# A change to a kernel

A Trainium2 kernel in raw Bass. Each change is traced through the code before it is run; then its result is given, and at the end why.

## The inputs

From the reference program:

~~~python
kernel_name = 'mk_decoder_preln_d1_seqx_r4_0616a1'
~~~

The reference program's inputs, by name, type and shape:

~~~text
x: float32 [32, 128, 512]
ctx_2048: float32 [32, 128, 512]
L0_attn_Wq: float32 [512, 512]
L0_attn_Wk: float32 [512, 512]
L0_attn_Wv: float32 [512, 512]
L0_attn_Wo: float32 [512, 512]
L0_attn_lq1: float32 [16]
L0_attn_lk1: float32 [16]
L0_attn_lq2: float32 [16]
L0_attn_lk2: float32 [16]
L0_xattn_Wq: float32 [128, 128]
L0_xattn_bq: float32 [128]
L0_xattn_Wk: float32 [128, 128]
L0_xattn_bk: float32 [128]
L0_xattn_Wv: float32 [128, 128]
L0_xattn_bv: float32 [128]
L0_xattn_Wo: float32 [128, 128]
L0_xattn_bo: float32 [128]
L0_ffn_gate_w: float32 [512, 32]
L0_ffn_w_gate: float32 [32, 512, 352]
L0_ffn_w_up: float32 [32, 512, 352]
L0_ffn_w_down: float32 [32, 352, 512]
L0_ffn_sw_gate: float32 [512, 704]
L0_ffn_sw_up: float32 [512, 704]
L0_ffn_sw_down: float32 [704, 512]
~~~

## The kernel

This version passes the check below. Parts that the changes do not touch are left out, as marked.

~~~python
import itertools
import math
import numpy as np
import concourse.bass as bass
from concourse import mybir
from contextlib import ExitStack
NB = 32
BLK = 256
NBLK = 127
ROOM = 4096
NROW = 32 * ROOM
LAMBDA_INIT = 0.8 - 0.6 * math.exp(-0.3 * 12)
BIG = 3.0e38
C_ID, C_TRI, C_ONE, C_SEL, C_COS, C_SIN, C_MSK, C_AB, C_BI = 0, 128, 256, 384, 512, 1024, 1536, 1664, 1667
C_BA = C_BI + 1
C_END = C_BA + 32
C_N = C_END + 1
# ... lines 18 to 24 stand in the diff
NTOK = NB * 128
FAR = 1.0e6
f32, f32r, bf16, i32 = mybir.dt.float32, mybir.dt.float32r, mybir.dt.bfloat16, mybir.dt.int32
ALU, ACT, AX = mybir.AluOpType, mybir.ActivationFunctionType, mybir.AxisListType
def drain(g):
    for _ in g:
        pass
def rest(n):
    for _ in range(n):
# ... lines 34 to 40 stand in the diff
        do("tops", m)
        if u == 0:
            do("load_x", b + 3)
            do("evict_v", b)
            do("copy_o", b - 2)
            do("wo", b - 2)
        if u == 1:
            do("q", b + 1)
        if u == 2:
            do("k", b + 1)
        if u == 3:
            do("v", b + 1)
        do("exps", m)
        do("weigh", m - 1)
        do("values", m - 2)
        do("turned", m - 1)
        do("copy_aw", m - 1)
        do("scaled", m - 2)
        if u == 0:
            do("turn_x", b + 1)
            do("copy_x", b + 1)
        if u == 1:
            do("add_x", b - 2)
            do("store_x", b - 2)
            do("square", b - 1)
        if u == 2:
            do("evict_q", b + 1)
            do("mean_square", b - 1)
            do("rms", b - 1)
            do("stats", b + 2)
        if u == 3:
            do("evict_k", b + 1)
# ... lines 73 to 142 stand in the diff
         [("s", n, s, NBLK + 2 + s) for n in range(PRE, NB) for s in range(2)])
N = len(ITEMS)
class Counts:
    def __init__(self):
        self.last = {}
        self.load, self.turn, self.out, self.row = {}, {}, {}, {}
        self.loaded, self.turned_by, self.outs = [], [], []
        y, rows, self.y = 0, 0, {}
        for n, (kind, a, i, k) in enumerate(ITEMS):
            self.last[k] = n
            if i == 0:
                self.loaded.append(n)
            self.load[n] = len(self.loaded) - 1
            if kind == "m" or i == 0:
                self.turned_by.append(n)
            self.turn[n] = len(self.turned_by) - 1
# ... lines 159 to 171 left out
        self.sums = []
        for a in range(PRE, NB):
            self.sums.append(a)
            if a - PRE < PRE:
                self.sums.append(a - PRE)
        self.sum = {a: c for c, a in enumerate(self.sums)}
    def load_free(self, f):
        n = self.loaded[f - NX]
        if ITEMS[n][0] == "s":
            return self.turn[n] + 1, 0
        return self.turn[n + 1] + 1, self.row[n + 1] + 1
# ... lines 183 to 251 left out
p_bo p_xT p_q p_k p_v p_s p_aw p_pv p_oT p_wo p_r p_vx p_tp p_nt p_at p_av p_su p_rc p_wx p_x3 p_g p_rk
p_cnt p_acr p_pl p_x p_gu p_h p_y
a_le a_xT a_qA a_vA a_e a_awT a_sq a_oT a_nt a_nm a_ng a_rc a_hi a_vh a_px a_ox a_x3 a_sg a_xt a_si a_ht a_sp
v_idb v_one v_lam v_bo v_pad v_na v_nx v_n3 v_xn v_qB v_kT v_nm v_nb v_cc v_aw v_o v_ms v_on v_x1 v_t
v_top v_r16 v_on2 v_x2 v_rt v_m v_si v_tab v_pl v_wr v_xt v_h v_ht v_y v_sp v_sum v_end
l_mh l_z l_vh l_pad l_na l_nx l_n3 l_tt l_ms l_lo l_tk""".split()
def build(nc, I, out):
    top = ExitStack()
    with top:
        def sb(stack, name, shape, dt=f32):
            return stack.enter_context(nc.sbuf_tensor(name, shape, dt))
        S = {n: top.enter_context(nc.semaphore("s_" + n)) for n in SIGNALS}
        XS = nc.dram_tensor("xs_sorted", (NROW, 512), f32, kind="Internal").ap()
        XE = nc.dram_tensor("xs_beside", (NROW, RE), f32, kind="Internal").ap()
        ps = top.enter_context(nc.psum_tensor("ps", [128, 8 * 512], f32))
        def bank(i, a=0, b=512):
            return ps[:, i * 512 + a:i * 512 + b]
        X1 = nc.dram_tensor("x_attended", (NB, 128, 512), f32, kind="Internal").ap()
        XN = nc.dram_tensor("x_normed", (NB, 128, 512), f32, kind="Internal").ap()
        AC = [nc.dram_tensor("sum_%d" % q, (NTOK + 128, 512), f32, kind="Internal").ap() for q in range(2)]
        KQ = nc.dram_tensor("kq_parts", (2, 2, 2, 128, 512), f32, kind="Internal").ap()
        CST = sb(top, "CST", [128, C_N])
        ident = CST[:, C_ID:C_ID + 128]
        mh = sb(top, "mh", [128, 16])
        zt = sb(top, "zt", [128, 1024])
        SI = sb(top, "SI", [128, NB, 8], i32)
        SV = sb(top, "SV", [128, 32])
        RM = sb(top, "RM", [128, 2, 32])
# ... lines 280 to 284 left out
        ox = sb(ax, "ox", [128, 512])
        rc = sb(ax, "rc", [128, 16, 32])
        on2 = sb(ax, "on2", [128, 2, 2, 512])
        x3 = sb(ax, "x3", [128, 2, 512])
# ... lines 289 to 291 left out
        XB = sb(ax, "XB", [128, NXB, 512])
# ... lines 293 to 332 left out
        xm = sb(ax, "xm", [128, 512])
        sX = sb(ax, "sX", [128, 2])
        sY = sb(ax, "sY", [128, 2])
# ... lines 336 to 341 left out
        R16 = sb(ax, "R16", [128, 2, 16])
        bo = sb(ax, "bo", [128, 1])
        G = sb(ax, "G", [128, 10])
# ... lines 345 to 347 left out
        LM = sb(ax, "LM", [128, 34])
# ... lines 349 to 385 left out
        block = top.enter_context(nc.Block())
        @block.tensor
        def _(pe):
            def turn(src, bk):
                for c in range(4):
                    m = pe.transpose(bank(bk, 128 * c, 128 * c + 128), src(c), ident)
                return m
# ... lines 393 to 397 left out
            def scores(m):
                b, u = divmod(m, 4)
# ... lines 400 to 419 left out
            def turn_x(b):
                pe.wait_ge(S["v_xn"], b + 1)
                bank0("a_xT", b + 1)
                turn(lambda c: xn[:, 128 * c:128 * c + 128], 0).then_inc(S["p_xT"], 1)
# ... lines 424 to 445 left out
            def turned(m):
                pe.wait_ge(S["v_aw"], m + 1)
                bank0("a_awT", m + 1)
                turn(lambda c: aw[:, c, :], 0).then_inc(S["p_aw"], 1)
            def values(m):
                b, u = divmod(m, 4)
# ... lines 452 to 463 left out
            def turn_o(b):
# ... lines 465 to 467 left out
                turn(lambda c: on[:, 128 * c:128 * c + 128], 0).then_inc(S["p_oT"], 1)
# ... lines 469 to 480 left out
            def top(n):
                b, r = divmod(n, 16)
# ... lines 483 to 491 left out
            def maxima(b, hh):
                g = 2 * b + hh
# ... lines 494 to 498 left out
            def score(n):
                g, r = divmod(n, 8)
# ... lines 501 to 511 left out
            def apply(g, sc):
                b, hh = divmod(g, 2)
# ... lines 514 to 520 left out
                for j in range(4):
                    e = pe.matmul(ps[32 * j:32 * j + 32, 7 * 512:8 * 512], vh[:, b % 2, sc, 4 * hh + j, :],
# ... lines 523 to 525 left out
            def last(b, hh):
                apply(2 * b + hh, 3)
            def rotate(b, kq, pm):
                if kq == 0:
                    pe.wait_ge(S["d_c%d" % (b % 2)], 16 * (b // 2 + 1))
                else:
                    pe.wait_ge(S["a_nm"], b + 1)
                bank0("v_t", 4 * b + 2 * kq + pm + 1)
                pe.matmul(bank(0), WX[:, 2 * kq + pm, :], xm[:, :] if kq else cx[:, b % 2, :], start=True, stop=True
                          ).then_inc(S["p_r"], 1)
            def keys_of(b, i):
                bank0("a_vh", 2 * b + i + 1)
                for j in range(2):
                    e = pe.matmul(bank(0, 256 * j, 256 * j + 256), cx[:, b % 2, 256 * i + 128 * j:256 * i + 128 * j + 128],
                                  WV[:, :], start=True, stop=True)
                e.then_inc(S["p_vx"], 1)
            def sums(b, hh):
# ... lines 543 to 552 stand in the diff
                bank0("v_on2", g + 1)
                turn(lambda c: rc[:, 4 * c:4 * c + 4, :], 0).then_inc(S["p_rc"], 1)
            def join(b):
                pe.wait_ge(S["v_on2"], 2 * b + 2)
                bank0("v_x2", b + 1)
                for hh in range(2):
                    e = pe.matmul(bank(0), WO[:, hh, :], on2[:, b % 2, hh, :], start=(hh == 0), stop=(hh == 1))
                e.then_inc(S["p_wx"], 1)
            def turn_g(b):
                pe.wait_ge(S["a_ng"], b + 1)
                bank0("a_x3", b + 1)
                turn(lambda c: x3[:, b % 2, c:512:4], 0).then_inc(S["p_x3"], 1)
            def gate(b):
                pe.wait_ge(S["a_x3"], b + 1)
                bank0("v_rt", 15 * b + 2)
# ... lines 568 to 570 left out
            def rank(b):
                pe.wait_ge(S["v_m"], b + 1)
                if b == 0:
                    pe.wait_ge(S["v_pad"], 1)
                bank0("v_rt", 15 * b + 13)
                pe.matmul(bank(0, 0, 32), CST[:, C_TRI:C_TRI + 128], M[:, :], start=True, stop=False)
                pe.matmul(bank(0, 0, 32), CST[:, C_ONE:C_ONE + 128], RM[:, b % 2, :],
                          start=False, stop=True).then_inc(S["p_rk"], 1)
            def cross_step(name, b, *at):
                steps = {"top": top, "score": score, "maxima": maxima, "last": last, "rotate": rotate,
                         "keys_of": keys_of, "sums": sums, "shares": shares, "join": join, "turn_g": turn_g, "gate": gate,
                         "rank": rank}
                if name in steps and 0 <= b < (16 * NB if name in ("score", "top") else NB):
                    steps[name](b, *at)
            pe.wait_ge(S["d_cst"], 16)
            pe.wait_ge(S["d_w"], 192)
# ... lines 587 to 593 stand in the diff
            cross_part(cross_step)
            pe.wait_ge(S["v_end"], 1)
            pe.wait_ge(S["a_px"], 16 * NB)
            def three(out_, lh, rh, first, last):
                pe.matmul(out_, lh(0), rh(0), start=first, stop=False)
                pe.matmul(out_, lh(0), rh(1), start=False, stop=False)
                return pe.matmul(out_, lh(1), rh(0), start=False, stop=last)
            def s1(n):
                kind, a, i, k = ITEMS[n]
                if kind == "s" and i == 1:
                    return
                t, f = C.turn[n], C.load[n]
                q = t % 2
                rows = XI[:, f % NX, i, :]
# ... lines 608 to 614 left out
            def s2(n):
                kind, a, i, k = ITEMS[n]
                q, xq = n % 2, C.turn[n] % 2
                pe.wait_ge(S["v_xt"], C.turn[n] + 1)
# ... lines 619 to 651 left out
            def table():
                pe.wait_ge(S["v_xt"], 1)
                pe.matmul(bank(0, 0, 32), CST[:, C_ONE:C_ONE + 128], RM[:, NB % 2, :],
# ... lines 655 to 659 left out
            def places():
                pe.wait_ge(S["v_pl"], 2)
                pe.wait_ge(S["v_xt"], 2)
                pe.matmul(bank(1, 0, 256), CST[:, C_ONE:C_ONE + 128], dg[:, :, :],
# ... lines 664 to 669 left out
        def _(act):
# ... lines 671 to 675 left out
            def evict_q(b):
# ... lines 677 to 679 left out
                act.activation(qA[:, b % 2, :, :], bank(5), ACT.Copy, scale=CST[:, C_AB:C_AB + 1]).then_inc(S["a_qA"], 1)
# ... lines 681 to 685 left out
            def exps(m):
# ... lines 687 to 690 left out
                sums = ps[:, 512 * (1 + 2 * d):512 * (3 + 2 * d)].rearrange("p (h k) -> p h k", k=128)
                for h in range(8):
                    e = act.activation(PA[:, d, h, :], sums[:, h, :], ACT.Exp, bias=nb4[:, d, h:h + 1], scale=0.25,
# ... lines 694 to 715 left out
                    {"copy_x": copy_x, "evict_q": evict_q, "evict_v": evict_v, "square": square, "copy_o": copy_o}[name](n)
            def maxima(b, hh):
                g = 2 * b + hh
                act.wait_ge(S["p_nt"], g + 1)
                if g:
                    act.wait_ge(S["d_nt"], 32 * g)
                else:
                    act.wait_ge(S["d_w"], 192)
                act.activation(NT[:, :], ps[0:4, 0:512], ACT.Copy).then_inc(S["a_nt"], 1)
            def score(n):
                act.wait_ge(S["p_at"], n + 1)
                if n >= 4:
                    act.wait_ge(S["p_av"], (n - 4) // 2 + 1)
                act.activation(PX[:, n % 4, :, :], ps[:, 5 * 512:7 * 512], ACT.Exp, scale=0.25).then_inc(S["a_px"], 1)
            def norm_m(b):
# ... lines 731 to 737 stand in the diff
                act.wait_ge(S["l_n3"], 3 * b + 3)
# ... lines 739 to 745 stand in the diff
                if b >= 2:
                    act.wait_ge(S["d_hl%d" % kq], 16 * (b - 1))
                act.activation(HI[:, b % 2, kq, :], T1[:, kq, 0, :], ACT.Copy).then_inc(S["a_hi"], 1)
            def keys_of(b, i):
                act.wait_ge(S["p_vx"], 2 * b + i + 1)
                if b == 0:
                    act.wait_ge(S["l_vh"], 2)
                if b >= 2:
                    act.wait_ge(S["p_av"], 8 * (b - 1))
                act.activation(vh[:, b % 2, 2 * i:2 * i + 2, :, 0:16].rearrange("p s h d -> p (s h) d"),
                               bank(0).rearrange("p (s h) -> p s h", h=32)[:, :, 0:16],
                               ACT.Copy).then_inc(S["a_vh"], 1)
            def copy_v(b, hh):
                g = 2 * b + hh
                act.wait_ge(S["p_av"], 4 * g + 4)
                if g:
                    act.wait_ge(S["v_on2"], g)
                act.activation(ox[:, :], bank(7), ACT.Copy).then_inc(S["a_ox"], 1)
            def expand(b, hh):
                g = 2 * b + hh
                act.wait_ge(S["v_r16"], g + 1)
                if g:
                    act.wait_ge(S["p_rc"], g)
                act.activation(rc[:, :, :], R16[:, hh, :].unsqueeze(2).broadcast_to([128, 16, 32]), ACT.Copy
                               ).then_inc(S["a_rc"], 1)
            def turn_g(b):
                act.wait_ge(S["p_x3"], b + 1)
# ... lines 773 to 789 stand in the diff
            def split(k):
                q = k % 2
                act.wait_ge(S["d_wt%d" % q], 64 * (k // 2 + 1))
                if k >= 2:
                    act.wait_ge(S["p_gu"], C.last[k - 2] + 1)
                for w in range(2):
                    for c in range(0, 4, 2):
                        act.activation(WG[q][:, 0, w, c:c + 2, :], WL[:, q, w, c:c + 2, :],
                                       ACT.Copy).then_inc(S["a_sp"], 1)
                        yield
                        yield
                if k >= 2:
                    act.wait_ge(S["p_y"], C.last[k - 2] + 1)
                for r, c0, c1 in ((128, 0, 2), (96, 2, 3)):
                    act.activation(WD[q][0:r, 0, c0:c1, :], DL[0:r, q, c0:c1, :], ACT.Copy).then_inc(S["a_sp"], 1)
                    yield
                    yield
            def s1(n):
# ... lines 808 to 810 left out
                t = C.turn[n]
# ... lines 812 to 829 left out
            def s4(n):
                kind, a, i, k = ITEMS[n]
                if n in C.out and kind == "s":
                    o = C.out[n]
                    act.wait_ge(S["v_y"], C.y[n])
                    act.dma_start(AC[1][128 * a:128 * a + 128, :], YO[:, o % NO, :]).then_inc(S["d_e%d" % o], 16)
            second_part(none, split, none, s1, s2, s3, s4, none, none)
        @block.vector
        def _(dve):
            def statistics(src, which, first, b):
                s, m = st6[:, which, :], mv[:, which, :]
                dve.bn_stats(s, src).then_inc(S[first], 1)
                dve.wait_ge(S[first], 2 * b + 1)
                dve.bn_aggr(m, s).then_inc(S[first], 1)
            def normed(src, dst, stats, last, final, b):
                dve.wait_ge(S[last], 3 * b + 3)
                dve.tensor_scalar(dst, src, stats[:, 0:1], stats[:, 1:2], ALU.subtract, ALU.mult).then_inc(S[final], 1)
            def stats(b):
                dve.wait_ge(S["d_x%d" % (b % NXB)], 16 * (b // NXB + 1))
                if b:
                    dve.wait_ge(S["v_xn"], b)
                statistics(XB[:, b % NXB, :], 0, "v_na", b)
            def norm_x(b):
                if b:
                    dve.wait_ge(S["p_xT"], b)
                normed(XB[:, b % NXB, :], xn[:, :], sA, "l_na", "v_xn", b)
            def tops(m):
# ... lines 857 to 860 left out
                sums = ps[:, 512 * (1 + 2 * d):512 * (3 + 2 * d)].rearrange("p (h k) -> p h k", k=128)
                dve.tensor_reduce(nm[:, :], sums, AX.X, ALU.max, negate=True).then_inc(S["v_nm"], 1)
# ... lines 863 to 866 left out
            def evict_q(b):
# ... lines 868 to 870 left out
                dve.tensor_scalar(qB[:, b % 2, :, :], bank(5), CST[:, C_AB + 1:C_AB + 2], None,
# ... lines 872 to 877 left out
            def weigh(m):
# ... lines 879 to 881 left out
                dve.reciprocal(RS[:, u, :], s2).then_inc(S["v_cc"], 1)
                dve.reciprocal(R1[:, u, :], s1).then_inc(S["v_cc"], 1)
# ... lines 884 to 896 left out
            def scaled(m):
                b, u = divmod(m, 4)
# ... lines 899 to 908 left out
            def mean_square(b):
# ... lines 910 to 912 left out
                dve.tensor_reduce(MS[:, :], SQ[:, :, :], AX.X, ALU.add).then_inc(S["v_ms"], 1)
# ... lines 914 to 917 left out
            def add_x(b):
                x = XB[:, b % NXB, :]
                dve.wait_ge(S["p_wo"], b + 1)
                dve.tensor_tensor(x, bank(6), x, ALU.add).then_inc(S["v_x1"], 1)
            def self_step(name, n):
                if name in ("tops", "weigh", "scaled"):
                    if 0 <= n < 4 * NB:
                        {"tops": tops, "weigh": weigh, "scaled": scaled}[name](n)
                elif name in ("stats", "norm_x", "evict_q", "evict_k", "mean_square", "norm_o", "add_x") and 0 <= n < NB:
                    {"stats": stats, "norm_x": norm_x, "evict_q": evict_q, "evict_k": evict_k,
                     "mean_square": mean_square, "norm_o": norm_o, "add_x": add_x}[name](n)
            def top(n):
                b, r = divmod(n, 16)
                g, p, qc = n // 8, r // 4 % 2, r % 4
                dve.wait_ge(S["p_tp"], n + 1)
                if r % 8 == 0 and g >= 2:
                    dve.wait_ge(S["p_nt"], g - 1)
                bk = 1 + 2 * (n % 2)
# ... lines 936 to 943 stand in the diff
            def stats_g(b):
# ... lines 945 to 951 stand in the diff
                if pm == 0 and b:
                    dve.wait_ge(S["l_lo"], 2 * b + kq - 1)
                dve.scalar_tensor_tensor(out=T1[:, kq, pm, :], in0=bank(0), scalar=BX[:, w:w + 1],
# ... lines 955 to 968 stand in the diff
            def gate(b):
                r0 = 15 * b
# ... lines 971 to 990 stand in the diff
                dve.match_replace(LM2[:, :], m8[:, :], LM[:, :], -BIG).then_inc(S["v_rt"], 1)
                dve.wait_ge(S["v_rt"], r0 + 9)
                if b:
                    dve.wait_ge(S["p_rk"], b)
                dve.tensor_scalar(M[:, :], LM2[:, 0:32], -BIG, None, ALU.is_equal).then_inc(S["v_m"], 1)
                dve.wait_ge(S["v_m"], b + 1)
                dve.tensor_tensor(RM[:, 1 - d, :], RM[:, d, :], M[:, :], ALU.add)
            def weights(b):
                d, r0 = b % 2, 15 * b
                dve.wait_ge(S["a_sg"], b + 1)
                dve.tensor_scalar(SG[:, :], SG[:, :], 1.0, None, ALU.add).then_inc(S["v_rt"], 1)
                dve.wait_ge(S["v_rt"], r0 + 10)
                dve.reciprocal(SG[:, :], SG[:, :]).then_inc(S["v_rt"], 1)
                dve.wait_ge(S["v_rt"], r0 + 11)
# ... lines 1005 to 1007 left out
                dve.reciprocal(SM[:, :], SM[:, :]).then_inc(S["v_si"], 1)
                dve.wait_ge(S["v_si"], 3 * b + 2)
                if b >= 2:
                    dve.wait_ge(S["d_sc%d" % d], 192 * (b // 2))
                dve.tensor_scalar(e3[:, d, X_SG:X_SG + 32], SG[:, :], SM[:, 0:1], None, ALU.mult).then_inc(S["v_rt"], 1)
            def rank(b):
                d, r0 = b % 2, 15 * b
                dve.wait_ge(S["p_rk"], b + 1)
                dve.tensor_tensor(SV[:, :], bank(0, 0, 32), CST[:, C_BA:C_BA + 32],
                                  ALU.add).then_inc(S["v_rt"], 1)
                dve.wait_ge(S["v_rt"], r0 + 13)
                dve.tensor_tensor(e3[:, d, X_SV:X_SV + 32], SV[:, :], M[:, :], ALU.mult).then_inc(S["v_rt"], 1)
                dve.tensor_scalar(e3[:, d, X_TOK:X_TOK + 1], CST[:, C_BI:C_BI + 1], float(128 * b), None, ALU.add)
                dve.wait_ge(S["v_rt"], r0 + 14)
                dve.max(S8[:, :], e3[:, d, X_SV:X_SV + 32]).then_inc(S["v_rt"], 1)
                dve.wait_ge(S["v_rt"], r0 + 15)
# ... lines 1024 to 1030 stand in the diff
            dve.tensor_copy(idb[:, :], ident).then_inc(S["v_idb"], 1)
            dve.tensor_copy(mkb[:, :, :], CST[:, C_MSK:C_MSK + 128].unsqueeze(1).broadcast_to([128, 4, 128])
                            ).then_inc(S["v_idb"], 1)
            dve.tensor_copy(NT[:, :].rearrange("p (r k) -> p r k", k=128),
                            CST[0:4, C_ONE:C_ONE + 128].unsqueeze(1).broadcast_to([4, 4, 128])).then_inc(S["v_one"], 1)
            dve.wait_ge(S["d_w"], 192)
            dve.tensor_tensor(lm[:, :, :], LQ[:, 0:4:2, :], LQ[:, 1:4:2, :], ALU.mult).then_inc(S["v_lam"], 1)
            dve.wait_ge(S["v_lam"], 1)
            dve.tensor_reduce(ls[:, :], lm[:, :, :], AX.X, ALU.add).then_inc(S["v_lam"], 1)
            dve.wait_ge(S["a_le"], 1)
            dve.tensor_tensor(neglam[:, :], le[:, 1:2], le[:, 0:1], ALU.subtract).then_inc(S["v_lam"], 1)
            dve.wait_ge(S["v_lam"], 3)
            dve.tensor_scalar(neglam[:, :], neglam[:, :], -LAMBDA_INIT, None, ALU.add).then_inc(S["v_lam"], 1)
            dve.memset(G[:, :], BIG)
            dve.memset(LM[:, :], BIG)
# ... lines 1046 to 1052 stand in the diff
            dve.wait_ge(S["a_px"], 16 * NB)
            dve.wait_ge(S["l_n3"], 3 * NB)
            for q in range(2):
                dve.wait_ge(S["d_sc%d" % q], 192 * NB // 2)
                dve.wait_ge(S["d_xs%d" % q], 16 * NB // 2)
                dve.wait_ge(S["d_xn%d" % q], 16 * NB // 2)
            dve.memset(jk[:, :, :], 0.0).then_inc(S["v_end"], 1)
            def split(k):
                q = k % 2
                m = 0
                for w in range(2):
                    for c in range(0, 4, 2):
                        yield
                        m += 1
                        dve.wait_ge(S["a_sp"], 6 * k + m)
# ... lines 1068 to 1077 left out
            def s1(n):
# ... lines 1079 to 1081 left out
                t, f = C.turn[n], C.load[n]
# ... lines 1083 to 1141 left out
            def table():
# ... lines 1143 to 1158 left out
                dve.tensor_scalar(er[:, 3:4], CST[:, C_BI:C_BI + 1], cu[:, 1, 31:32], FAR, ALU.is_ge,
                                  ALU.mult).then_inc(S["v_tab"], 1)
                dve.tensor_scalar(er[:, 2:3], CST[:, C_BI:C_BI + 1], 1.0, cu[:, 1, 31:32], ALU.add,
# ... lines 1162 to 1164 left out
                for q, (b0, b1) in enumerate(((cu[:, 1, :], CST[:, C_ONE:C_ONE + 32]), (cu[:, 1, :], nbf[:, :]),
# ... lines 1166 to 1190 left out
            def places():
                dve.wait_ge(S["p_pl"], 1)
                for i in range(2):
                    if i:
                        dve.wait_ge(S["v_pl"], 5)
                    dve.tensor_scalar(pl[:, 0, :], bank(1, 0, 128), CST[:, C_BI:C_BI + 1], float(128 * i), ALU.add,
# ... lines 1197 to 1204 left out
        def _(pool):
# ... lines 1206 to 1228 left out
            def stats_m(b):
                if b:
                    pool.wait_ge(S["a_nm"], b)
                power(b, 1, sX, "v_nx", "l_nx")
            def stats_g(b):
                if b:
                    pool.wait_ge(S["a_ng"], b)
                power(b, 2, sY, "v_n3", "l_n3")
            def total(b, kq):
                pool.wait_ge(S["v_t"], 4 * b + 2 * kq + 2)
                pool.tensor_tensor(T1[:, kq, 0, :], T1[:, kq, 0, :], T1[:, kq, 1, :], ALU.add).then_inc(S["l_tt"], 1)
            def low(b, kq):
# ... lines 1241 to 1246 left out
            def spread(b, k):
# ... lines 1248 to 1250 left out
                    pool.wait_ge(S["a_ng"], b + 1)
                    if b == 0:
                        pool.wait_ge(S["d_z"], 16 * NZ)
                        pool.wait_ge(S["l_pad"], 1)
                for rows, beside in ((XS, x3), (XE, e3)):
                    pool.indirect_dma_start(
                        out=rows[:, :], out_offset=bass.IndirectOffsetOnAxis(ap=SI[:, b, k:k + 1], axis=0),
                        in_=beside[:, d, :], in_offset=None).then_inc(S["d_sc%d" % d], 16)
            def cross_step(name, b, *at):
                steps = {"stats_m": stats_m, "stats_g": stats_g, "total": total, "low": low, "spread": spread}
                if name in steps and 0 <= b < (16 * NB if name in ("score", "top") else NB):
                    steps[name](b, *at)
            pool.memset(mh[:, :], -0.5).then_inc(S["l_mh"], 1)
            pool.memset(zt[:, :], 0.0).then_inc(S["l_z"], 1)
            pool.memset(vh[:, :, :, :, :], 0.0).then_inc(S["l_vh"], 1)
# ... lines 1266 to 1272 stand in the diff
            pool.wait_ge(S["v_end"], 1)
            def s1(n):
                kind, a, i, k = ITEMS[n]
                if kind == "s":
                    return
                r, f = C.row[n], C.load[n]
                tok, end = EI[:, f % NX, i, X_TOK:X_TOK + 1], CST[:, C_END:C_END + 1]
                pool.wait_ge(S["v_wr"], r + 1)
                if r:
                    pool.wait_ge(S["l_tk"], 3 * r)
                pool.tensor_scalar(tg[:, 0:1], WR[:, r % 4:r % 4 + 1], 0.0, None, ALU.is_gt).then_inc(S["l_tk"], 1)
                pool.tensor_tensor(tg[:, 1:2], tok, end, ALU.subtract).then_inc(S["l_tk"], 1)
                pool.wait_ge(S["l_tk"], 3 * r + 2)
                pool.tensor_scalar(TI[:, r % 8:r % 8 + 1], tg[:, 0:1], tg[:, 1:2], end, ALU.mult,
                                   ALU.add).then_inc(S["l_tk"], 1)
            def added(n):
# ... lines 1289 to 1298 left out
                pool.indirect_dma_start(
                    out=AC[r % 2][:, :], out_offset=bass.IndirectOffsetOnAxis(ap=TI[:, r % 8:r % 8 + 1], axis=0),
                    in_=YO[:, o % NO, :], in_offset=None, compute_op=ALU.add).then_inc(S["d_o%d" % (o % NO)], 16)
            def load_sum(c):
                if c >= len(C.sums):
# ... lines 1304 to 1306 left out
                a = C.sums[c]
                for q in range(2):
                    pool.dma_start(CB[:, c % NC, q, :], AC[q][128 * a:128 * a + 128, :]
# ... lines 1310 to 1326 left out
        def _(sp):
            def load_x(b):
                if b >= NXB:
                    sp.wait_ge(S["d_st%d" % (b % NXB)], 16 * (b // NXB))
                sp.dma_start(XB[:, b % NXB, :], I["x"][b, :, :]).then_inc(S["d_x%d" % (b % NXB)], 16)
            def store_x(b):
                sp.wait_ge(S["v_x1"], b + 1)
                sp.dma_start(X1[b, :, :], XB[:, b % NXB, :]).then_inc(S["d_st%d" % (b % NXB)], 16)
# ... lines 1335 to 1337 left out
                if name == "store_x" and 0 <= n < NB:
                    store_x(n)
                if name == "load_x" and n == 4:
                    zeros()
            def zeros():
                sp.wait_ge(S["l_z"], 1)
                for z in zrows:
                    sp.dma_start(z, zt[:, :]).then_inc(S["d_z"], 16)
                for e in range(32):
                    sp.dma_start(XE[ROOM * e:ROOM * e + BLK, :].rearrange("(p i) d -> p (i d)", i=2), zt[:, 0:2 * RE]
                                 ).then_inc(S["d_z"], 16)
                for i in range(NB // 2):
                    sp.dma_start(AC[1][256 * i:256 * i + 256, :].rearrange("(p i) d -> p (i d)", i=2), zt[:, 0:1024]
                                 ).then_inc(S["d_z"], 16)
# ... lines 1352 to 1359 stand in the diff
                    sp.wait_ge(S["d_xs%d" % (b % 2)], 16 * ((b - NXB) // 2 + 1))
                sp.dma_start(XB[:, q, :], X1[b, :, :]).then_inc(S["d_x%d" % q], 16)
            def load_c(b):
                if b >= 2:
                    sp.wait_ge(S["p_vx"], 2 * (b - 1))
                    sp.wait_ge(S["p_r"], 4 * (b - 2) + 2)
                sp.dma_start(cx[:, b % 2, :], I["ctx"][b, :, :]).then_inc(S["d_c%d" % (b % 2)], 16)
            def maxima(b, hh):
                sp.wait_ge(S["a_nt"], 2 * b + hh + 1)
                for i in range(2):
                    sp.dma_start(QS[64 * i + 48:64 * i + 49, b % 2, 2 * hh:2 * hh + 2, :].bitcast(f32),
                                 NT[2 * i:2 * i + 2, :].bitcast(f32)).then_inc(S["d_nt"], 16)
            def away(b, kq):
                d = b % 2
                sp.wait_ge(S["l_lo"], 2 * b + kq + 1)
                if b >= 2:
                    sp.wait_ge(S["p_tp"], 16 * (b - 1))
                sp.dma_start(KQ[d, kq, :, :, :].rearrange("r p t -> p r t"), HL[:, d, kq, :, :].bitcast(f32)
                             ).then_inc(S["d_hl%d" % kq], 16)
            def stack(b, kq, hh):
                d = b % 2
                to, done = (KS, QS)[kq], S["d_s%d" % (2 * d + hh)]
                parts = KQ[d, kq, :, :, :].rearrange("r (p i c) t -> i r c p t", i=2, c=16)
                sp.wait_ge(S["d_hl%d" % kq], 16 * (b + 1))
                if b >= 2:
                    sp.wait_ge(S["p_at"], 16 * (b - 2) + 8 * hh + 8)
                for i in range(2):
                    for r, row in ((0, 16 * kq), (1, 16 * kq + 16), (0, 32 * (1 - kq))):
                        sp.dma_start(to[64 * i + row:64 * i + row + 16, d, 2 * hh:2 * hh + 2, :].bitcast(f32),
# ... lines 1389 to 1395 stand in the diff
            def cross_step(name, b, *at):
                steps = {"maxima": maxima, "away": away, "stack": stack, "join": join, "norm_g": norm_g,
                         "load_y": load_y, "load_c": load_c}
                if name in steps and 0 <= b < (16 * NB if name in ("score", "top") else NB):
                    steps[name](b, *at)
            sp.dma_start(CST[:, :], I["cst"]).then_inc(S["d_cst"], 16)
            load_x(0)
            for n, w in enumerate(("Wq", "Wk", "Wv", "Wo")):
                sp.dma_start(WA[:, n, :, :], I[w].rearrange("(c p) n -> p c n", p=128)).then_inc(S["d_w"], 16)
            sp.dma_start(WX[:, :, :], I["wx"]).then_inc(S["d_w"], 16)
            sp.dma_start(WV[:, :], I["wv"]).then_inc(S["d_w"], 16)
            sp.dma_start(WO[:, :, :], I["wo"]).then_inc(S["d_w"], 16)
            sp.dma_start(BX[:, :], I["bx"]).then_inc(S["d_w"], 16)
            sp.dma_start(GW[:, :, :], I["gate_w"].rearrange("(p c) n -> p c n", c=4)).then_inc(S["d_w"], 16)
            sp.dma_start(LQ[:, :, :], I["lq"].partition_broadcast(128)).then_inc(S["d_w"], 16)
            sp.wait_ge(S["v_one"], 1)
# ... lines 1412 to 1418 stand in the diff
            def land(k):
                q, w = k % 2, SETS[k]
                if k >= 2:
                    sp.wait_ge(S["a_sp"], 6 * (k - 1))
                    sp.wait_ge(S["v_sp"], 6 * (k - 1))
                done = S["d_wt%d" % q]
                if isinstance(w, str):
                    s = int(w[1])
                    for i, name in enumerate(("sw_gate", "sw_up")):
                        sp.dma_start(WL[:, q, i, :, :], I[name][:, 352 * s:352 * s + 352]
                                     .rearrange("(p c) n -> p c n", c=4)).then_inc(done, 16)
                    sp.dma_start(DL[:, q, 0:2, :], I["sw_down"][352 * s:352 * s + 256, :]
                                 .rearrange("(c p) n -> p c n", p=128)).then_inc(done, 16)
                    sp.dma_start(DL[0:96, q, 2, :], I["sw_down"][352 * s + 256:352 * s + 352, :]).then_inc(done, 16)
# ... lines 1433 to 1477 left out
def constants():
# ... lines 1479 to 1483 left out
    c[:, C_SEL:C_SEL + 128] = p[:, None] == (p[None, :] // 32) * 32 + 16
# ... lines 1485 to 1500 left out
def laid_out(inputs):
# ... lines 1502 to 1513 left out
    for hh in range(2):
        for j in range(4):
            rows = 16 * (4 * hh + j) + np.arange(16)
            wv[:, 128 * hh + 32 * j:128 * hh + 32 * j + 16] = g["L0_xattn_Wv"][rows, :].T
            wo[32 * j:32 * j + 16, hh, :] = g["L0_xattn_Wo"][:, rows].T
            bx[32 * j:32 * j + 16, 4 + hh] = g["L0_xattn_bv"][rows]
    bx[:, 6] = g["L0_xattn_bo"]
    a = {
        "x": g["x"], "ctx": g["ctx_2048"], "cst": constants(), "wx": wx, "wv": wv, "wo": wo, "bx": bx,
        "Wq": g["L0_attn_Wq"], "Wk": g["L0_attn_Wk"], "Wv": g["L0_attn_Wv"], "Wo": g["L0_attn_Wo"],
        "lq": np.stack([g["L0_attn_lq1"], g["L0_attn_lk1"], g["L0_attn_lq2"], g["L0_attn_lk2"]]),
# ... lines 1525 to 1541 left out
~~~

## The check

Each version is built for the chip and then run in the instruction-level simulator with its race detector on. The run must end, and the outputs must be finite and agree with the reference within bounds. A version can fail by a data race, a semaphore race, a deadlock, NaN or inf, wrong values, a read of memory that it has not written, or a refusal by the build. The simulator fills memory that was never written with NaN and refuses most reads of bytes that still belong to an earlier tile. The race detector takes semaphore waits and drains, with what follows from them, as order. Queue order serves between TensorE's matmuls and transposes, except in the row-tile case below; on another engine it does not order a compute instruction's write after an earlier compute instruction's read, whatever the distance. It also counts as data races, when nothing orders them, two engines on one PSUM bank and 32-partition quadrant, reads included; two matmuls from different row tiles of one tiling mode into one bank and quadrant; and two Pool instructions in which different Q7 cores both read or both write the same 16 partitions, the cores being counted from each operand's start partition. A wait on an engine's compute instruction covers its earlier compute instructions. Most reads of SBUF or PSUM bytes last written under another tensor's name are refused, padding included.

## Change 1, to the kernel above

~~~diff
--- before.py
+++ after.py
@@ -18,7 +18,7 @@
 NZ = 64 + NB // 2 + 2
 NXB = 6
 XL = [len(range(q, NB, NXB)) for q in range(NXB)]
-LAG = 12
+LAG, AHEAD = 12, 14
 PRE = 4
 NX, NO, NC = 3, 4, 4
 RE, X_SV, X_SG, X_TOK = 80, 0, 32, 64
@@ -34,7 +34,10 @@
         yield
 def none(*_):
     return iter(())
-def self_part(do):
+def place_of(b):
+    q = (b + 2) % NXB
+    return q, (b + 2) // NXB - (q < 2)
+def self_part(do, do_cross):
     for m in range(-8, 4 * NB + 6):
         b, u = divmod(m, 4)
         do("scores", m)
@@ -73,70 +76,76 @@
             do("norm_o", b - 1)
             do("turn_o", b - 1)
             do("norm_x", b + 2)
+        if m >= 4 * NB + 6 - AHEAD:
+            for n in range(2):
+                cross_round(do_cross, 2 * (m - (4 * NB + 6)) + n)
 def cross_part(do):
-    for n in range(-28, 16 * (NB + 4)):
-        b, r = divmod(n, 16)
-        if 0 <= n - LAG < 16 * NB:
-            do("score", n - LAG)
-        if 0 <= n < 16 * NB:
-            do("top", n)
-        if r == 0:
-            do("rank", b - 4)
-            do("expand", b - 2, 1)
-            do("stats_g", b - 3)
-        if r == 1:
-            do("maxima", b - 1, 1)
-            do("norm_m", b + 1)
-        if r in (2, 3, 5, 6):
-            do("rotate", b + 1, r // 5, (r - 2) % 3)
-        if r == 2:
-            do("norm_g", b - 3)
-        if r == 4:
-            do("shares", b - 2, 1)
-            do("total", b + 1, 0)
-            do("load_y", b + 2)
-        if r == 5:
-            do("last", b - 1, 0)
-            do("high", b + 1, 0)
-        if r == 6:
-            do("copy_v", b - 1, 0)
-            do("low", b + 1, 0)
-        if r == 7:
-            do("sums", b - 1, 0)
-            do("total", b + 1, 1)
-            do("away", b + 1, 0)
-        if r == 8:
-            do("keys_of", b, 0)
-            do("expand", b - 1, 0)
-            do("high", b + 1, 1)
-        if r == 9:
-            do("maxima", b, 0)
-            do("low", b + 1, 1)
-            do("stats_m", b + 2)
-            do("stack", b + 1, 0, 0)
-        if r == 10:
-            do("shares", b - 1, 0)
-            do("away", b + 1, 1)
-        if r == 11:
-            do("turn_g", b - 3)
-        if r == 12:
-            do("keys_of", b, 1)
-            do("stack", b + 1, 1, 0)
-        if r == 13:
-            do("gate", b - 3)
-            do("last", b - 1, 1)
-            do("load_c", b + 2)
-            do("stack", b + 1, 0, 1)
-        if r == 14:
-            do("join", b - 2)
-            do("choose", b - 3)
-            do("copy_v", b - 1, 1)
-            do("stack", b + 1, 1, 1)
-        if r == 15:
-            do("sums", b - 1, 1)
-            do("weights", b - 3)
-        if r >= 10:
-            do("spread", b - 4, r - 10)
+    for n in range(16 * (NB + 4)):
+        cross_round(do, n)
+def cross_round(do, n):
+    b, r = divmod(n, 16)
+    if 0 <= n - LAG < 16 * NB:
+        do("score", n - LAG)
+    if 0 <= n < 16 * NB:
+        do("top", n)
+    if r == 0:
+        do("keys_of", b, 0)
+        do("expand", b - 2, 1)
+        do("stats_g", b - 3)
+    if r == 1:
+        do("maxima", b - 1, 1)
+        do("narrow", b - 4)
+        do("norm_m", b + 1)
+    if r in (2, 3, 5, 6):
+        do("rotate", b + 1, r // 5, (r - 2) % 3)
+    if r == 4:
+        do("shares", b - 2, 1)
+        do("choose", b - 4)
+        do("norm_g", b - 3)
+        do("total", b + 1, 0)
+        do("load_y", b + 2)
+    if r == 5:
+        do("last", b - 1, 0)
+        do("high", b + 1, 0)
+    if r == 6:
+        do("copy_v", b - 1, 0)
+        do("low", b + 1, 0)
+    if r == 7:
+        do("sums", b - 1, 0)
+        do("weights", b - 4)
+        do("total", b + 1, 1)
+        do("away", b + 1, 0)
+    if r == 8:
+        do("rank", b - 4)
+        do("expand", b - 1, 0)
+        do("high", b + 1, 1)
+    if r == 9:
+        do("maxima", b, 0)
+        do("low", b + 1, 1)
+        do("stats_m", b + 2)
+        do("stack", b + 1, 0, 0)
+    if r == 10:
+        do("shares", b - 1, 0)
+        do("away", b + 1, 1)
+    if r == 11:
+        do("turn_g", b - 3)
+    if r == 12:
+        do("keys_of", b, 1)
+        do("stack", b + 1, 1, 0)
+    if r == 13:
+        do("gate", b - 3)
+        do("last", b - 1, 1)
+        do("load_c", b + 2)
+        do("stack", b + 1, 0, 1)
+    if r == 14:
+        do("join", b - 2)
+        do("copy_v", b - 1, 1)
+        do("stack", b + 1, 1, 1)
+    if r == 15:
+        do("sums", b - 1, 1)
+        do("soften", b - 3)
+    if r >= 10:
+        do("spread", b - 4, r - 10)
 SETS = ["s0", "s1"] + list(range(NBLK)) + ["s0", "s1"]
 ITEMS = ([("s", n, s, s) for n in range(PRE) for s in range(2)] +
          [("m", b, i, b + 2) for b in range(NBLK) for i in range(2)] +
@@ -543,10 +552,7 @@
                 g = 2 * b + hh
                 pe.wait_ge(S["a_ox"], g + 1)
                 bank0("v_r16", g + 1)
-                for c in range(4):
-                    e = pe.matmul(bank(0, 4 * c, 4 * c + 4), ox[:, 128 * c:128 * c + 128],
-                                  CST[:, C_SEL:C_SEL + 128:32], start=True, stop=True)
-                e.then_inc(S["p_su"], 1)
+                turn(lambda c: ox[:, 128 * c:128 * c + 128], 0).then_inc(S["p_su"], 1)
             def shares(b, hh):
                 g = 2 * b + hh
                 pe.wait_ge(S["a_rc"], g + 1)
@@ -587,7 +593,7 @@
             for hh in range(2):
                 m = pe.matmul(bank(7, 0, 1), WO[:, hh, :], BX[:, 4 + hh:5 + hh], start=(hh == 0), stop=(hh == 1))
             m.then_inc(S["p_bo"], 1)
-            self_part(self_step)
+            self_part(self_step, cross_step)
             pe.wait_ge(S["a_e"], 4 * NB)
             pe.wait_ge(S["a_vA"], NB)
             pe.wait_ge(S["v_x1"], NB)
@@ -731,7 +737,7 @@
                 act.wait_ge(S["l_nx"], 3 * b + 3)
                 if b:
                     act.wait_ge(S["p_r"], 4 * b)
-                act.activation(xm[:, :], XB[:, b % NXB, :], ACT.Identity, bias=sX[:, 0:1], scale=sX[:, 1:2]
+                act.activation(xm[:, :], XB[:, place_of(b)[0], :], ACT.Identity, bias=sX[:, 0:1], scale=sX[:, 1:2]
                                ).then_inc(S["a_nm"], 1)
             def norm_g(b):
                 d = b % 2
@@ -739,7 +745,7 @@
                 if b >= 2:
                     act.wait_ge(S["d_sc%d" % d], 192 * (b // 2))
                     act.wait_ge(S["d_xn%d" % d], 16 * (b // 2))
-                act.activation(x3[:, d, :], XB[:, b % NXB, :], ACT.Identity, bias=sY[:, 0:1], scale=sY[:, 1:2]
+                act.activation(x3[:, d, :], XB[:, place_of(b)[0], :], ACT.Identity, bias=sY[:, 0:1], scale=sY[:, 1:2]
                                ).then_inc(S["a_ng"], 1)
             def high(b, kq):
                 act.wait_ge(S["l_tt"], 2 * b + kq + 1)
@@ -773,17 +779,17 @@
                 if b:
                     act.wait_ge(S["p_g"], b)
                 act.activation(x3T[:, :, :], bank(0), ACT.Copy).then_inc(S["a_x3"], 1)
-            def choose(b):
+            def soften(b):
                 act.wait_ge(S["v_rt"], 15 * b + 2)
                 act.activation(SG[:, :], SG[:, :], ACT.Exp).then_inc(S["a_sg"], 1)
             def cross_step(name, b, *at):
                 steps = {"score": score, "maxima": maxima, "norm_m": norm_m, "norm_g": norm_g, "high": high,
-                         "keys_of": keys_of, "copy_v": copy_v, "expand": expand, "turn_g": turn_g, "choose": choose}
+                         "keys_of": keys_of, "copy_v": copy_v, "expand": expand, "turn_g": turn_g, "soften": soften}
                 if name in steps and 0 <= b < (16 * NB if name in ("score", "top") else NB):
                     steps[name](b, *at)
             act.wait_ge(S["v_lam"], 2)
             act.activation(le[:, :], ls[:, :], ACT.Exp).then_inc(S["a_le"], 1)
-            self_part(self_step)
+            self_part(self_step, cross_step)
             cross_part(cross_step)
             act.wait_ge(S["v_end"], 1)
             act.wait_ge(S["p_rk"], NB)
@@ -936,8 +942,8 @@
                 dve.tensor_reduce(NM[:, g % 2, qc, p:4:2], ps[:, 512 * bk:512 * bk + 1024].rearrange("p (i k) -> p i k", k=512),
                                   AX.X, ALU.max, negate=True).then_inc(S["v_top"], 1)
             def stats_m(b):
-                q = b % NXB
-                dve.wait_ge(S["d_x%d" % q], 16 * (XL[q] + b // NXB + 1))
+                q, before = place_of(b)
+                dve.wait_ge(S["d_x%d" % q], 16 * (XL[q] + before + 1))
                 if b:
                     dve.wait_ge(S["l_nx"], 3 * b)
                 statistics(XB[:, q, :], 1, "v_nx", b)
@@ -945,7 +951,7 @@
                 dve.wait_ge(S["v_x2"], b + 1)
                 if b:
                     dve.wait_ge(S["l_n3"], 3 * b)
-                statistics(XB[:, b % NXB, :], 2, "v_n3", b)
+                statistics(XB[:, place_of(b)[0], :], 2, "v_n3", b)
             def rotate(b, kq, pm):
                 w, tab = 2 * kq + pm, (C_COS, C_SIN)[pm]
                 dve.wait_ge(S["p_r"], 4 * b + w + 1)
@@ -955,14 +961,14 @@
                                          in1=CST[:, tab:tab + 512], op0=ALU.add, op1=ALU.mult).then_inc(S["v_t"], 1)
             def sums(b, hh):
                 dve.wait_ge(S["p_su"], 2 * b + hh + 1)
-                dve.reciprocal(R16[:, hh, :], bank(0, 0, 16)).then_inc(S["v_r16"], 1)
+                dve.reciprocal(R16[:, hh, :], bank(0)[:, 16:512:32]).then_inc(S["v_r16"], 1)
             def shares(b, hh):
                 dve.wait_ge(S["p_rc"], 2 * b + hh + 1)
                 if b >= 2:
                     dve.wait_ge(S["p_wx"], b - 1)
                 dve.tensor_tensor(on2[:, b % 2, hh, :], bank(0), ox[:, :], ALU.mult).then_inc(S["v_on2"], 1)
             def join(b):
-                y = XB[:, b % NXB, :]
+                y = XB[:, place_of(b)[0], :]
                 dve.wait_ge(S["p_wx"], b + 1)
                 dve.scalar_tensor_tensor(out=y, in0=bank(0), scalar=bo[:, 0:1], in1=y, op0=ALU.add,
                                          op1=ALU.add).then_inc(S["v_x2"], 1)
@@ -971,20 +977,22 @@
                 dve.wait_ge(S["p_g"], b + 1)
                 dve.tensor_copy(LM[:, 0:32], bank(0, 0, 32)).then_inc(S["v_rt"], 1)
                 dve.tensor_scalar(SG[:, :], bank(0, 0, 32), -1.0, None, ALU.mult).then_inc(S["v_rt"], 1)
-                groups = LM[:, 0:32].rearrange("p (g k) -> p g k", k=8)
+            def narrow(b):
+                r0 = 15 * b
                 dve.wait_ge(S["v_rt"], r0 + 1)
-                dve.tensor_reduce(G[:, 0:4], groups, AX.X, ALU.max).then_inc(S["v_rt"], 1)
+                dve.tensor_reduce(G[:, 0:4], LM[:, 0:32].rearrange("p (g k) -> p g k", k=8), AX.X, ALU.max).then_inc(S["v_rt"], 1)
                 dve.wait_ge(S["v_rt"], r0 + 3)
                 dve.max(m8[:, :], G[:, :]).then_inc(S["v_rt"], 1)
                 dve.wait_ge(S["v_rt"], r0 + 4)
                 dve.match_replace(G2[:, :], m8[:, :], G[:, :], -BIG).then_inc(S["v_rt"], 1)
                 dve.wait_ge(S["v_rt"], r0 + 5)
                 dve.tensor_scalar(KP[:, :], G2[:, 0:4], -BIG, -1e30, ALU.not_equal, ALU.mult).then_inc(S["v_rt"], 1)
+            def choose(b):
+                d, r0 = b % 2, 15 * b
+                groups = LM[:, 0:32].rearrange("p (g k) -> p g k", k=8)
                 dve.wait_ge(S["v_rt"], r0 + 6)
                 dve.tensor_tensor(groups, groups, KP[:, :].unsqueeze(2).broadcast_to([128, 4, 8]),
                                   ALU.add).then_inc(S["v_rt"], 1)
-            def choose(b):
-                d, r0 = b % 2, 15 * b
                 dve.wait_ge(S["v_rt"], r0 + 7)
                 dve.max(m8[:, :], LM[:, :]).then_inc(S["v_rt"], 1)
                 dve.wait_ge(S["v_rt"], r0 + 8)
@@ -1024,7 +1032,7 @@
                 dve.tensor_scalar(SI[:, b, :], S8[:, :], -1.0, None, ALU.add).then_inc(S["v_si"], 1)
             def cross_step(name, b, *at):
                 steps = {"top": top, "stats_m": stats_m, "stats_g": stats_g, "rotate": rotate, "sums": sums, "shares": shares,
-                         "join": join, "gate": gate, "choose": choose, "weights": weights, "rank": rank}
+                         "join": join, "gate": gate, "narrow": narrow, "choose": choose, "weights": weights, "rank": rank}
                 if name in steps and 0 <= b < (16 * NB if name in ("score", "top") else NB):
                     steps[name](b, *at)
             dve.wait_ge(S["d_cst"], 16)
@@ -1046,7 +1054,7 @@
             dve.memset(RM[:, :, :], 0.0).then_inc(S["v_pad"], 1)
             dve.wait_ge(S["p_bo"], 1)
             dve.tensor_tensor(bo[:, :], bank(7, 0, 1), BX[:, 6:7], ALU.add).then_inc(S["v_bo"], 1)
-            self_part(self_step)
+            self_part(self_step, cross_step)
             cross_part(cross_step)
             dve.wait_ge(S["v_rt"], 15 * NB)
             dve.wait_ge(S["p_rk"], NB)
@@ -1266,7 +1274,7 @@
             pool.wait_ge(S["l_vh"], 1)
             pool.memset(vh[:, :, :, :, 16:17], 1.0).then_inc(S["l_vh"], 1)
             pool.wait_ge(S["l_mh"], 1)
-            self_part(self_step)
+            self_part(self_step, cross_step)
             pool.wait_ge(S["v_x1"], NB)
             pool.memset(e3[:, :, X_TOK:RE], 0.0).then_inc(S["l_pad"], 1)
             cross_part(cross_step)
@@ -1352,8 +1360,8 @@
                 for q in range(2):
                     sp.dma_start(AC[q][NTOK:NTOK + 128, :], zt[:, 0:512]).then_inc(S["d_z"], 16)
             def load_y(b):
-                q = b % NXB
-                if b < NXB:
+                q, before = place_of(b)
+                if before == 0:
                     sp.wait_ge(S["d_st%d" % q], 16 * XL[q])
                 else:
                     sp.wait_ge(S["a_ng"], b - NXB + 1)
@@ -1389,7 +1397,7 @@
                                      parts[i, r][:, 2 * hh:2 * hh + 2, :]).then_inc(done, 16)
             def join(b):
                 sp.wait_ge(S["v_x2"], b + 1)
-                sp.dma_start(AC[0][128 * b:128 * b + 128, :], XB[:, b % NXB, :]).then_inc(S["d_xs%d" % (b % 2)], 16)
+                sp.dma_start(AC[0][128 * b:128 * b + 128, :], XB[:, place_of(b)[0], :]).then_inc(S["d_xs%d" % (b % 2)], 16)
             def norm_g(b):
                 sp.wait_ge(S["a_ng"], b + 1)
                 sp.dma_start(XN[b, :, :], x3[:, b % 2, :]).then_inc(S["d_xn%d" % (b % 2)], 16)
@@ -1412,7 +1420,7 @@
             for i in range(2):
                 sp.dma_start(KS[64 * i + 48:64 * i + 49, :, :, :].rearrange("p d q t -> p (d q) t").bitcast(f32),
                              NT[i:i + 1, :].unsqueeze(1).broadcast_to([1, 8, 512]).bitcast(f32)).then_inc(S["d_w"], 16)
-            self_part(self_step)
+            self_part(self_step, cross_step)
             cross_part(cross_step)
             sp.wait_ge(S["v_end"], 1)
             sp.wait_ge(S["p_rk"], NB)
~~~

### Trace

**Step 1, the hunks.**
- `LAG, AHEAD = 12, 14`: LAG is unchanged and AHEAD is new.
- `place_of` gives new XB slots. `self_part` takes `do_cross` and emits cross rounds at its tail.
- `cross_part` starts at 0. `keys_of(b,0)` moves r8→r0, `rank` r0→r8, `norm_g` r2→r4. `choose` and `weights` move a round later, and `narrow` and `soften` are new.
- PE `sums` becomes four transposes into bank 0, and DVE `sums` reads columns 16:512:32.
- XB indices change in `norm_m`, `norm_g`, `stats_m`, `stats_g`, DVE `join`, `load_y` and SP `join`.
- DVE `gate` is split into `gate`, `narrow` and `choose` (LM, G, m8, KP, v_rt).
- Five engine blocks pass `cross_step`.

**Step 2, which rounds move.** `m >= 134-14 = 120`, and m ends at 133. At m=120 n is -28,-27; at m=127 it is -14,-13; at m=133 it is -2,-1. `cross_part` continues at 0, so all rounds -28..-1 are kept once. The live calls are load_y(0) at m=120, stats_m(0) m=122, load_c(0) m=124, norm_m(0) m=126, rotate(0,0,·) m=127, load_y(1) m=128, rotate(0,1,·) m=128 and 129, stats_m(1) m=130, and the totals, highs, lows, aways and stacks of block 0. `top` and `score` need n>=0, so PE reaches banks 1–7 only after its `a_e`, `a_vA` and `v_x1` waits.

**Step 3, XB slots.** place_of(0)=(2,0), (3)=(5,0), (4)=(0,6//6-1=0), (5)=(1,0), (6)=(2,1), (10)=(0,1), (31)=(3,5). The last self tenants are 26→2, 27→3, 28→4, 29→5, 30→0, 31→1. XL is 6,6,5,5,5,5. load_y(0) waits `d_st2 >= 80`, met by store_x(26), issued at m=113. load_y(1) waits d_st3 for store_x(27) at m=117. So SP does not wait on a later command of its own. stats_m(0) waits `d_x2 >= 16*(5+0+1)=96`: five loads plus this one. For b=4 it is 16*7=112, with six self loads, and for b=6 it is 112. All agree.

**Step 4, is X1[0] stored when load_y(0) reads it?** The old wait on d_st0 covered it; the new one names d_st2. On SP, load_x(6) waited `d_st0 >= 16`, and load_x up to 31 (m=112) covers stores 0..25. Stores 26..31 are covered by load_y(0)..load_y(5), each naming one of the six slots. Every X1[b] read is therefore behind its own store's full count.

**Step 5, slot reuse.** load_y(6) overwrites slot 2, held by cross block 0. It waits `a_ng >= 1` and `d_xs0 >= 16`. place_of keeps the period of 6, so the tenant is exactly b-6. ACT's read in norm_g and the store of join are covered.

**Step 6, bank 0 inside the self tail.** `bank0("v_t", ...)` precedes each rotate; its body is left out, though its calls name the evacuating semaphore for every user of the bank. At m=127 PE issues rotate(0,0,0) after all self steps of m, and DVE evacuates it in its own round of m=127, behind self work whose PE producers come earlier. PE's second rotate waits v_t 1, which DVE supplies. At m=128 the next self user waits v_t 2. No cycle appears. rotate kq=0 needs d_c0 (m=124); kq=1 needs a_nm 1 (ACT, m=126), which needs l_nx 3 (Pool, m=122), which needs v_nx (DVE, m=122).

**Step 7, the rest of that chain.** Pool total(0,0) at m=128 waits v_t 2. ACT high(0,0) waits l_tt 1 in the same m, one round later. Pool low at m=129 follows, then SP away at m=129. store_x(31) at m=133 comes behind stack waits that need no store. Could T1, HI, HL or xm share bytes with self buffers? Their declarations are mostly left out; xm is its own `sb(ax, ...)`, and no hunk changes an allocation. This stays unseen.

**Step 8, e3 padding.** Pool still waits `v_x1 >= NB` before the memset of `e3[:, :, X_TOK:RE]`, but now after rounds -28..-1. DVE writes e3's token column in rank(0) at n=72. By then DVE has waited l_nx and l_n3 values from Pool instructions after the memset (stats_m(2) at n=9, consumed before stats_m(3)), so the write is ordered.

**Step 9, the sums.** The old matmul gave bank[t,4c+j] = ox[32j+16,128c+t]. The transpose gives bank[t,128c+p] = ox[p,128c+t]. Column 16+32k with k=4c+j is 128c+32j+16, the same element in the same order, 16 of them (16..496). Output is one 2 KiB bank in fp32, and all columns are written. ox is fully written by copy_v. The increment rides on the last transpose, and matmuls complete in program order by the Trainium skill's TensorE page. One PSUM input to `reciprocal` is legal.

**Step 10, v_rt counts.** gate(b) at 16(b+3)+13 gives 1,2; narrow at 16(b+4)+1 gives 3..6; choose at +4 gives 7..9; weights at +7 gives 10..12; rank at +8 gives 13..15; gate(b+1) comes at +13. The increments keep their order, with no foreign one between. For b=0 narrow waits 1, 3, 4, 5; choose waits 6, 7, 8, 9. `d` and `groups` are defined in `choose`, and `r0` in `narrow`.

**Step 11, overwrites on DVE.** gate(b+1) writes LM: its last reader, match_replace (9), was waited on. It writes SG: the last reader is the e3 multiply (12), covered by rank's wait r0+13. KP's read is increment 7, waited on. G's match_replace read is 5, waited on. ACT soften(b) at 16(b+3)+15 waits 15b+2, and weights waits a_sg b+1. M and RM are guarded by `p_rk >= b` in choose, and PE rank(b) at r8 follows choose at r4.

**Step 12, PE rank and spread.** rank registers bank 0 with 15b+13; the next user is maxima at r9, while DVE rank at r8 needs only p_rk. spread starts at r10, after SI at r8. The last trip, b=35, runs narrow, choose, weights, rank and spread for 31; `16*(NB+4)` rounds include it.

**Step 13, keys_of at r0.** cx[b%2] was waited for by PE in rotate(b,0,0), one round earlier. ACT waits `p_av >= 8*(b-1)`; for b=2 that is 8, supplied by last(0,1) at 16+13=29, before n=32. No deadlock follows. load_c(b+2) at r13 waits p_vx 2(b+1), met by r0 and r12.

**Step 14, norm_g at r4.** d_sc for block b-2 comes from spreads ending at 16(b+2)+15, earlier than 16(b+3)+4. turn_g at r11 and the SP copy follow. load_y(b+2) waits a_ng b-3, already issued on ACT in the round before.

**Step 15, weighing.** No fault emerges from the printed lines. The riskiest new access is load_y(0) at m=120, which writes XB slot 2 and reads X1[0] while self work runs; `sp.wait_ge(S["d_st%d" % q], 16 * XL[q])` closes the slot and the earlier load_x waits close X1. The residual risk is a shared scratch in left-out declarations. A pass is forecast.

Verdict before the run: it passes the check (chance of passing: 82 in 100).

### Result

The version passed the check. It also gave the right result on a Trainium2 chip.

## Why change 1 passed

A near version deadlocked:

~~~text
DeadlockException: Deadlock detected!
simulate(): machine quiescent with 19 timeline(s) still parked — deadlock:
  core 0 I-29254: parked on SemWait { wait: SyncWait { sync_type: semaphore, id: 217, ant_name: Some("s_v_nb"), wait_mode: sem_ge_imm, wait_value: Some(113), wait_reg: None }, receive_overhead_ns: 4 }
  core 0 I-39422: parked on SemWait { wait: SyncWait { sync_type: semaphore, id: 105, ant_name: Some("s_d_x2"), wait_mode: sem_ge_imm, wait_value: Some(96), wait_reg: None }, receive_overhead_ns: 7 }
[cut]
~~~

From that version to this one:

~~~diff
--- before.py
+++ after.py
@@ -19,5 +19,5 @@
 NXB = 6
 XL = [len(range(q, NB, NXB)) for q in range(NXB)]
-LAG, AHEAD = 12, 28
+LAG, AHEAD = 12, 14
 PRE = 4
 NX, NO, NC = 3, 4, 4
@@ -78,5 +78,6 @@
             do("norm_x", b + 2)
         if m >= 4 * NB + 6 - AHEAD:
-            cross_round(do_cross, m - (4 * NB + 6))
+            for n in range(2):
+                cross_round(do_cross, 2 * (m - (4 * NB + 6)) + n)
 def cross_part(do):
     for n in range(16 * (NB + 4)):
~~~

The easiest break is SP waiting for a store that it issues later itself. `load_y(0)` takes slot 2 and waits `d_st2 >= 80`: five stores, the fifth being `store_x(26)` at m=113.

Here `LAG, AHEAD = 12, 14` with `2 * (m - (4 * NB + 6)) + n` runs two cross rounds per step from m=120. So `load_y(0)` (round -28) is at m=120, behind m=113. `load_y(1)` (round -12) is at m=128, behind `store_x(27)` at m=117.

The near version used `AHEAD = 28` and one round per step, `m - (4 * NB + 6)`, from m=106. That puts `load_y(0)` at m=106, seven steps before the store it awaits. SP works in queue order, so it stops there and the fifth store is never issued. The message shows the consequence: a timeline parked on `s_d_x2` at 96, which is `stats_m(0)`'s wait, 16*(5+0+1). The park on `s_v_nb` at 113 is likely downstream. SP's own park is likely in the cut part.

The deciding rule comes from the code: a wait on a queue must not name an increment that the same queue issues later.

The trace in hindsight. The forecast was right. Step 3 decided it: `store_x(26)` at m=113 precedes `load_y(0)` at m=120, and 117 precedes 128 for the next.

False steps:
- Step 1, "move a round later": `choose` moves 6 rounds, `weights` 8.
- Step 2, "The live calls are": the list leaves out `load_c(1)`, round -3, at m=132. It has no wait, since b < 2.
- Step 13, "one round earlier": `rotate(b,0,0)` is 14 rounds before `keys_of(b,0)`.
- Step 14, "in the round before": `norm_g(b-4)` is 16 rounds before `load_y(b+2)`.

None alters an order. Steps 6 and 12 rested on the unprinted `bank0`. Step 7's doubt about shared allocations is settled for these runs by the passing result.

To carry over. When work of a later phase is pulled into the tail of an earlier loop on the same queues, compute for each pulled wait that names an increment of its own queue the loop step that issues the awaited increment, and check that it is issued before the wait.
